# A change to a kernel

A Trainium2 kernel in Tile for eight cores. Each change is traced through the code before it is run; then its result is given, and at the end why.

## The inputs

From the reference program:

~~~python
kernel_name = 'mk_prb_d1_jaxref_r4_6cadab'
~~~

The reference program's inputs, by name, type and shape, before any split over the cores:

~~~text
L0_attn_x: bfloat16 [4, 1024, 512]
L0_attn_Wq_down: bfloat16 [512, 192]
L0_attn_q_norm_w: bfloat16 [192]
L0_attn_Wq_up: bfloat16 [192, 2048]
L0_attn_Wq_pe: bfloat16 [192, 1024]
L0_attn_Wkv_down: bfloat16 [512, 128]
L0_attn_kv_norm_w: bfloat16 [128]
L0_attn_Wkv_up: bfloat16 [128, 2048]
L0_attn_Wk_pe: bfloat16 [512, 64]
L0_attn_k_pe_norm_w: bfloat16 [64]
L0_attn_Wo: bfloat16 [2048, 512]
L0_ffn_weight: bfloat16 [512, 512]
L0_ffn_rram_variation: bfloat16 [512, 512]
~~~

## The kernel

This version passes the check below.

~~~python
import ml_dtypes
import numpy as np
import concourse.bass as bass
from concourse import mybir
from concourse.libnrt import PhysicalAddress, get_dma_mask_from_physical, logical_to_physical_core_id
F32 = mybir.dt.float32
BF16 = mybir.dt.bfloat16
AF = mybir.ActivationFunctionType
ALU = mybir.AluOpType
POOL, SP = mybir.EngineType.Pool, mybir.EngineType.SP
T = 1024
D = 512
H = 16
SCALE = (128 + 64) ** (-0.5)
def input_shard_spec():
    all8 = ("core_a", "core_b", "hbm")
    return {
        "L0_attn_x": (("core_a", "core_b"), None, None),
        "L0_attn_Wq_up": (None, all8),
        "L0_attn_Wo": (all8, None),
        "L0_ffn_weight": (all8, None),
        "L0_ffn_rram_variation": (all8, None),
    }
def _tables():
    inv = (1.0 / np.float32(10000.0) ** (np.arange(0, 64, 2, dtype=np.float32) / np.float32(64))).astype(np.float32)
    pos = np.arange(T, dtype=np.float32)
    fr = np.outer(pos, inv).astype(np.float32)
    emb = np.concatenate([fr, fr], axis=-1)
    cos, sin = np.cos(emb).astype(np.float32), np.sin(emb).astype(np.float32)
    sgn = np.concatenate([-np.ones(32), np.ones(32)]).astype(np.float32)
    nat = np.zeros((2, 128, 2, 4, 64), np.float32)
    csq = np.zeros((2, 128, 512), np.float32)
    mask = np.zeros((2, 128, 2, 64), np.float32)
    for h in range(2):
        p = np.array([256 * j + 128 * b + 64 * h + r for j in range(4) for b in range(2) for r in range(64)])
        csq[h, :64] = cos[p].T
        csq[h, 64:] = sin[p].T
        nat[h, :, 0] = cos[p].reshape(4, 128, 64).transpose(1, 0, 2)
        nat[h, :, 1] = (sin * sgn)[p].reshape(4, 128, 64).transpose(1, 0, 2)
        tri = (np.arange(64)[:, None] <= np.arange(64)[None, :]).astype(np.float32)
        for b in range(2):
            mask[h, 64 * b:64 * b + 64, b] = tri
            mask[h, 64 * (1 - b):64 * (1 - b) + 64, b] = float(h)
    mq = np.full((2, 128, 2, 128), -1e30, np.float32)
    for h in range(2):
        for b in range(2):
            for t in range(b + 1):
                mq[h, 64 * b:64 * b + 64, t] = 0.0 if t < b else (mask[h, :, b].T - 1.0) * 1e30
    bf = ml_dtypes.bfloat16
    packed_mask = np.ascontiguousarray(mask.reshape(2, 128, 128).astype(bf)).view(np.float32)
    own = np.concatenate([nat.reshape(2, 128, 512), csq, packed_mask], axis=2)
    return own, np.eye(128).astype(bf), mq.reshape(2, 128, 256)
def route(arm, rank):
    lg = arm.logical - arm.logical % 8 + rank
    phys = logical_to_physical_core_id(lg, arm.node_id_4, trn_type="TRN2")
    pa = PhysicalAddress.from_phys(phys)
    return pa, get_dma_mask_from_physical(int(arm) % 128, phys)
def engines(mask, first, n):
    es = [e for e in range(16) if mask >> e & 1]
    return sum(1 << e for e in es[first:first + n])
def kernel(tc, ins, outs):
    from contextlib import ExitStack
    nc = tc.nc
    out = outs[0]
    own_np, id_np, mq_np = _tables()
    own_d = nc.inline_tensor(own_np, name="own_tables")
    id_d = nc.inline_tensor(id_np, name="ident")
    mq_d = nc.inline_tensor(mq_np, name="cmask_q")
    nc.scalar.preload_act_table_set("natural_log_exp_and_others")
    with ExitStack() as es:
        cp = es.enter_context(tc.sbuf_pool(name="const", bufs=1))
        ep = es.enter_context(tc.sbuf_pool(name="early", bufs=1))
        ap_ = es.enter_context(tc.sbuf_pool(name="attn", bufs=1))
        psS = es.enter_context(tc.psum_pool(name="psS", bufs=2))
        psG = es.enter_context(tc.psum_pool(name="psG", bufs=4))
        recv = cp.tile([128, 4, 256], BF16, name="recv")
        wqaG = cp.tile([128, 8, 512], BF16, name="wqaG")
        woG = cp.tile([128, 8, 1280], BF16, name="woG")
        every = [cp.tile([128, 8, 512], BF16, name=f"every{j}") for j in range(4)]
        redo = [nc.dram_tensor(f"redo{j}", [128, 8, 512], BF16) for j in range(4)]
        flags = cp.tile([2, 8, 16], F32, name="flags")
        cc = es.enter_context(tc.collective(
            replica_groups=[list(range(8))],
            shared_outs=[recv[:], wqaG[:], woG[:], flags[:]] + [e[:] for e in every + redo], sems=9))
        body(nc, tc, cc, ins, out, cp, ep, ap_, psS, psG, recv, wqaG, woG, every, redo, flags, own_d, id_d, mq_d)
def body(nc, tc, cc, ins, out, cp, ep, ap_, psS, psG, recv, wqaG, woG, every, redo, flags, own_d, id_d, mq_d):
        s_kv, s_wqa, s_wo, s_flag, s_redo, *s_out = cc.sems
        x = ins["L0_attn_x"]
        pid = nc.sync.partition_id()
        half = pid % 2
        xown = cp.tile([128, 4, 512], BF16, name="xown")
        wd = ep.tile([128, 4, 384], BF16, name="wd")
        wkv = ep.tile([128, 2, 128], BF16, name="wkv")
        wqup = ep.tile([128, 2, 256], BF16, name="wqup")
        wo = ep.tile([128, 2, 512], BF16, name="wo")
        fw = ep.tile([64, 512], BF16, name="fw")
        fr = ep.tile([64, 512], BF16, name="fr")
        wper = ep.tile([128, 2, 16, 64], BF16, name="wper", tag="wper")
        wpe = cp.tile([128, 2, 16, 2, 64], BF16, name="wpe")
        ident = cp.tile([128, 128], BF16, name="ident")
        own = cp.tile([128, 1088], F32, name="own")
        nat = own[:, 0:512].rearrange("p (a i d) -> p a i d", a=2, d=64)
        csq = own[:, 512:1024]
        maskt = own[:, 1024:1088].bitcast(BF16).rearrange("p (a d) -> p a d", a=2)
        qnw = cp.tile([128, 2], BF16, name="qnw")
        kvw = cp.tile([128, 1], BF16, name="kvw")
        kpw = cp.tile([128, 64], BF16, name="kpw")
        qnwf = cp.tile([128, 2], F32, name="qnwf")
        kvwf = cp.tile([128, 1], F32, name="kvwf")
        eps = cp.tile([128, 2], F32, name="eps")
        nc.gpsimd.memset(eps[:, 0:1], 1e-5)
        nc.gpsimd.memset(eps[:, 1:2], 1e-6)
        nc.vector.memset(wqup[96:128, :, :], 0.0)
        nc.vector.memset(wpe[96:128, :, :, :, :], 0.0)
        nc.gpsimd.memset(qnw[:], 0.0)
        xo = x[0].rearrange("(j b h r) d -> b h r j d", b=2, h=2, r=64)
        def ld(e, o, i):
            return e.dma_start(o, i)
        ld(nc.scalar, ident[:], id_d[:, :])
        ld(nc.scalar, wqup[0:96], ins["L0_attn_Wq_up"].rearrange("(c p) n -> p c n", p=96))
        ld(nc.scalar, wd[:, :, 128:192], ins["L0_attn_Wk_pe"].rearrange("(k p) n -> p k n", p=128))
        ld(nc.scalar, wd[:, :, 0:128], ins["L0_attn_Wkv_down"].rearrange("(k p) n -> p k n", p=128))
        for b2 in range(2):
            ld(nc.sync, xown[64 * b2:64 * b2 + 64, :, :], xo[b2, bass.ds(half, 1)].squeeze(0))
        ld(nc.sync, wkv[:], ins["L0_attn_Wkv_up"].rearrange("c (a r d) -> r c a d", a=2, r=8)[bass.ds(pid, 1)].squeeze(0))
        ld(nc.sync, wd[:, :, 192:384], ins["L0_attn_Wq_down"].rearrange("(k p) n -> p k n", p=128))
        ld(nc.gpsimd, qnw[0:96], ins["L0_attn_q_norm_w"].rearrange("(c p) -> p c", p=96))
        ld(nc.gpsimd, kvw[:], ins["L0_attn_kv_norm_w"][:].unsqueeze(1))
        ld(nc.gpsimd, kpw[:], ins["L0_attn_k_pe_norm_w"][:].unsqueeze(0).to_broadcast([128, 64]))
        ld(nc.sync, own[:], own_d[bass.ds(half, 1)].squeeze(0))
        ld(nc.sync, wper[0:96], ins["L0_attn_Wq_pe"].rearrange("(c p) (h d) -> p c h d", p=96, d=64))
        ld(nc.sync, wo[:], ins["L0_attn_Wo"].rearrange("(h p) n -> p h n", p=128))
        ld(nc.sync, fw[:], ins["L0_ffn_weight"][:, :])
        ld(nc.sync, fr[:], ins["L0_ffn_rram_variation"][:, :])
        def act_copy(o, i, scale=None):
            if scale is None:
                nc.scalar.copy(o, i)
            else:
                nc.scalar.activation(o, i, AF.Copy, scale=scale)
        def dve_copy(o, i, scale=None):
            if scale is None:
                nc.vector.tensor_copy(o, i)
            else:
                nc.vector.tensor_scalar(o, i, scale, None, ALU.mult)
        cnt = [0]
        def ev(o, i, scale=None):
            cnt[0] += 1
            (act_copy if cnt[0] % 2 else dve_copy)(o, i, scale)
        wkT = ep.tile([128, 2, 128], BF16, name="wkT")
        wqT = ep.tile([128, 4, 128], BF16, name="wqT")
        pt = psG.tile([128, 4, 128], BF16, name="pt", tag="g")
        for i in range(2):
            nc.tensor.transpose(pt[:, i, :], wkv[:, i, :], ident[:])
        act_copy(wkT[:], pt[:, 0:2, :])
        pt = psG.tile([128, 4, 128], BF16, name="pt", tag="g")
        for c in range(2):
            for i in range(2):
                nc.tensor.transpose(pt[:, 2 * c + i, :], wqup[:, c, 128 * i:128 * i + 128], ident[:])
        dve_copy(wqT[:], pt[:])
        pw = psG.tile([128, 512], F32, name="pw", tag="g")
        for i in range(4):
            nc.tensor.matmul(pw[:, 128 * i:128 * i + 128], wqT[:, i, :], wkT[:, 0, :], start=(i == 0), stop=(i == 3))
        wqaS = ep.tile([128, 512], BF16, name="wqaS")
        act_copy(wqaS[:], pw[:])
        cc.remote_dma_broadcast_einops(wqaG[:], wqaS[:], remote_sem=s_wqa, repeat="R p f -> S p R f")
        cc.wait_inc(s_wqa, 16, acquire=[wqaG[:]])
        ckvT = cp.tile([128, 4, 2, 128], BF16, name="ckvT")
        kpeT = cp.tile([128, 4, 2, 128], BF16, name="kpeT")
        cqT = cp.tile([128, 2, 512], BF16, name="cqT")
        ckv1 = cp.tile([128, 4, 2, 130], BF16, name="ckv1")
        kn = ep.tile([128, 4, 64], F32, name="kn")
        stg = ep.tile([128, 4, 256], BF16, name="stg")
        nc.gpsimd.memset(ckv1[:, :, :, 128:130], 1.0)
        mv = ep.tile([128, 4, 2], F32, name="mv")
        lt = ep.tile([128, 4], F32, name="lt")
        rst = ep.tile([128, 4], F32, name="rst")
        ss = ep.tile([128, 4, 3], F32, name="ss")
        lt2 = ep.tile([128, 4, 3], F32, name="lt2")
        rs2 = ep.tile([128, 4, 3], F32, name="rs2")
        cqn = ep.tile([128, 4, 2, 128], BF16, name="cqn")
        nc.gpsimd.memset(cqn[:, :, :, 96:128], 0.0)
        t1 = ep.tile([128, 4, 64], F32, name="t1")
        t2 = ep.tile([128, 4, 64], F32, name="t2")
        kr = stg[:, :, 128:256]
        nc.vector.tensor_copy(qnwf[:], qnw[:])
        nc.vector.tensor_copy(kvwf[:], kvw[:])
        def rms(pd, j, s):
            a, b = ((0, 128), (128, 192), (192, 384))[s]
            sq = ep.tile([128, 192], BF16, name="sqj", tag="sqj", bufs=2)
            nc.scalar.activation(sq[:, 0:b - a], pd[:, a:b], AF.Square, scale=float((b - a) ** -0.5), accum_out=ss[:, j, s:s + 1])
        pds = []
        for q in range(2):
            js = slice(2 * q, 2 * q + 2)
            for j in (2 * q, 2 * q + 1):
                st = ep.tile([128, 6], F32, name="st", tag="st", bufs=4)
                nc.vector.bn_stats(st[:], xown[:, j, :])
                nc.vector.bn_aggr(mv[:, j, :], st[:])
            nc.scalar.activation(lt[:, js], mv[:, js, 1], AF.Ln, bias=eps[:, 0:1])
            nc.scalar.activation(rst[:, js], lt[:, js], AF.Exp, scale=-0.5)
        for q in range(2):
            js = slice(2 * q, 2 * q + 2)
            for j in (2 * q, 2 * q + 1):
                xn = ep.tile([128, 512], BF16, name="xn", tag="xn", bufs=4)
                nc.vector.tensor_scalar(xn[:], xown[:, j, :], mv[:, j, 0:1], rst[:, j:j + 1], ALU.subtract, ALU.mult)
                pt = psS.tile([128, 4, 128], BF16, name="pt", tag="ps")
                for k in range(4):
                    nc.tensor.transpose(pt[:, k, :], xn[:, 128 * k:128 * k + 128], ident[:])
                xT = ep.tile([128, 4, 128], BF16, name="xT", tag="xT", bufs=4)
                ev(xT[:], pt[:])
                pd = psG.tile([128, 512], F32, name="pd", tag="g")
                for k in range(4):
                    nc.tensor.matmul(pd[:, 0:384], xT[:, k, :], wd[:, k, :], start=(k == 0), stop=(k == 3))
                for s in (2, 0, 1):
                    rms(pd, j, s)
                pds.append(pd)
        for q in range(2):
            js = slice(2 * q, 2 * q + 2)
            nc.scalar.activation(lt2[:, js], ss[:, js], AF.Ln, bias=eps[:, 1:2])
            nc.scalar.activation(rs2[:, js], lt2[:, js], AF.Exp, scale=-0.5)
            for j in (2 * q, 2 * q + 1):
                nc.vector.tensor_scalar(cqn[:, j, :, 0:96], pds[j][:, 192:384].rearrange("p (c d) -> p c d", c=2), rs2[:, j, 2:3], None, ALU.mult)
            pt = psS.tile([128, 2, 2, 128], BF16, name="pt", tag="ps")
            for c in range(2):
                for t in range(2):
                    nc.tensor.transpose(pt[:, c, t, :], cqn[:, 2 * q + t, c, :], ident[:])
            for c in range(2):
                (act_copy if c else dve_copy)(cqT[:, c, 256 * q:256 * q + 256], pt[:, c].rearrange("p a b -> p (a b)"), qnwf[:, c:c + 1])
            for j in (2 * q, 2 * q + 1):
                act_copy(stg[:, j, 0:128], pds[j][:, 0:128], rs2[:, j, 0:1])
                nc.vector.scalar_tensor_tensor(kn[:, j, :], pds[j][:, 128:192], rs2[:, j, 1:2], kpw[:], ALU.mult, ALU.mult)
        nc.vector.tensor_tensor(t1[:], kn[:], nat[:, 0], ALU.mult)
        nc.gpsimd.tensor_tensor(t2[:, :, 0:32], kn[:, :, 32:64], nat[:, 1, :, 0:32], ALU.mult)
        nc.gpsimd.tensor_tensor(t2[:, :, 32:64], kn[:, :, 0:32], nat[:, 1, :, 32:64], ALU.mult)
        nc.vector.tensor_tensor(kr[:, :, 0:64], t1[:], t2[:], ALU.add)
        nc.vector.tensor_copy(kr[:, :, 64:96], kr[:, :, 32:64])
        nc.vector.tensor_scalar(kr[:, :, 96:128], kr[:, :, 0:32], -1.0, None, ALU.mult)
        for arm in tc.SwitchCoreId([POOL], n=256):
            pa, msk = route(arm, arm.logical % 8 ^ 1)
            cc.remote_dma_fused([
                bass.RemoteDMATransfer(
                    dma_engine_mask=engines(msk, 8 * b2, 8),
                    srcs=[stg[64 * b2:64 * b2 + 64]],
                    dsts=[bass.Dst(recv[64 * (1 - b2):64 * (1 - b2) + 64], rid=pa.rid, pnc=pa.pnc, write_sem=s_kv.sem)],
                    alu_op=bass.HOSTGEN_ALU_COPY)
                for b2 in range(2)])
        cc.wait_inc(s_kv, 16, acquire=[recv[:]])
        for dd in range(2):
            (nc.gpsimd if dd else nc.vector).tensor_copy(wpe[0:96, :, :, dd, :], wper[0:96])
        def key_side(src, b0):
            for b2 in range(2):
                p = 64 * (b2 ^ b0)
                nc.vector.tensor_copy(ckv1[p:p + 64, :, b2, 0:128], src[p:p + 64, :, 0:128])
            for dst, lo, sc in ((ckvT, 0, kvwf[:, 0:1]), (kpeT, 128, None)):
                pt = psS.tile([128, 4, 2, 64], BF16, name="pt", tag="ps")
                for j in range(4):
                    nc.tensor.transpose(pt[:, j].rearrange("p a b -> p (a b)"), src[:, j, lo:lo + 128], ident[:])
                for b2 in range(2):
                    p = 64 * (b2 ^ b0)
                    ev(dst[:, :, b2, p:p + 64], pt[:, :, b2 ^ b0, :], sc)
        qa = cp.tile([128, 16, 512], BF16, name="qa")
        qp = cp.tile([128, 16, 512], BF16, name="qp")
        def qproj(h, pool=psG, tag="g"):
            pa_ = pool.tile([128, 512], F32, name="pqa", tag=tag)
            pp = pool.tile([128, 512], F32, name="pqp", tag=tag)
            for c in range(2):
                nc.tensor.matmul(pa_[:], wqaG[:, h // 2, 256 * c + 128 * (h % 2):256 * c + 128 * (h % 2) + 128], cqT[:, c, :],
                                 start=(c == 0), stop=(c == 1))
            for c in range(2):
                nc.tensor.matmul(pp[:], wpe[:, c, h].rearrange("p a b -> p (a b)"), cqT[:, c, :], start=(c == 0), stop=(c == 1))
            nc.scalar.copy(qa[:, h, :], pa_[:])
            return nc.vector.tensor_tensor(qp[:, h, :], pp[:], csq, ALU.mult).ins
        qproj(0)
        qproj(1)
        key_side(stg, 0)
        for h in range(2, 6):
            qproj(h)
        woS = ep.tile([128, 1280], BF16, name="woS")
        wr = ep.tile([128, 512], BF16, name="wr")
        nc.gpsimd.memset(wr[64:128, :], 0.0)
        pw = psS.tile([128, 1024], F32, name="ps", tag="ps")
        for e in range(2):
            nc.tensor.matmul(pw[:, 512 * e:512 * e + 512], wkT[:, 1, :], wo[:, e, :], start=True, stop=True)
        ev(woS[:, 0:1024], pw[:], kvwf[:, 0:1])
        fa = ep.tile([64, 512], F32, name="fa")
        fb = ep.tile([64, 512], F32, name="fb")
        nc.vector.tensor_scalar(fa[:], fw[:], 0.2, 0.6, ALU.is_gt, ALU.mult)
        nc.vector.tensor_scalar(fb[:], fw[:], -0.2, -0.6, ALU.is_lt, ALU.mult)
        nc.gpsimd.tensor_tensor(fa[:], fa[:], fb[:], ALU.add)
        nc.gpsimd.tensor_tensor(wr[0:64, :], fa[:], fr[:], ALU.add)
        pt = psG.tile([128, 4, 128], BF16, name="pt", tag="g")
        for c in range(4):
            nc.tensor.transpose(pt[:, c, :], wr[:, 128 * c:128 * c + 128], ident[:])
        ev(woS[:, 1024:1280].rearrange("p (a b) -> p a b", b=64), pt[:, :, 0:64])
        cc.remote_dma_broadcast_einops(woG[:], woS[:], remote_sem=s_wo, repeat="R p f -> S p R f")
        cc.wait_inc(s_wo, 16, acquire=[woG[:]])
        key_side(recv, 1)
        for h in range(6, 10):
            qproj(h)
        xqT = cp.tile([128, 4, 512], BF16, name="xqT")
        thr = ep.tile([128, 2, 4], F32, name="thr")
        std = ep.tile([128, 4], F32, name="std")
        def ffn_x():
            nc.scalar.activation(std[:], lt[:], AF.Exp, scale=0.5)
            nc.vector.scalar_tensor_tensor(thr[:, 0], std[:], 0.33, mv[:, :, 0], ALU.mult, ALU.add)
            nc.vector.scalar_tensor_tensor(thr[:, 1], std[:], -0.33, mv[:, :, 0], ALU.mult, ALU.add)
        def ffn_tr(j):
            lo = ep.tile([128, 512], BF16, name="xlo", tag="xlo", bufs=2)
            xq = ep.tile([128, 512], BF16, name="xq", tag="xq", bufs=2)
            nc.vector.tensor_scalar(lo[:], xown[:, j, :], thr[:, 1, j:j + 1], None, ALU.is_lt)
            nc.vector.scalar_tensor_tensor(xq[:], xown[:, j, :], thr[:, 0, j:j + 1], lo[:], ALU.is_gt, ALU.subtract)
            pt = psG.tile([128, 4, 128], BF16, name="pt", tag="g")
            for c in range(4):
                nc.tensor.transpose(pt[:, c, :], xq[:, 128 * c:128 * c + 128], ident[:])
            ev(xqT[:, :, 128 * j:128 * j + 128], pt[:], 0.5)
        NDG = 3
        pdg = [cp.tile([128, 2, 4, 128], BF16, name=f"pdg{i}") for i in range(NDG)]
        for t in pdg:
            nc.gpsimd.memset(t[:, 1, :, 0:64], 0.0)
        dgc = [0]
        r_all = cp.tile([128, 4, 16], F32, name="r_all")
        ones = cp.tile([128, 128], BF16, name="ones")
        nc.gpsimd.memset(ones[:], 1.0)
        def scores(j, g, c):
            ps = psS.tile([128, 1024], F32, name="ps", tag="ps")
            qs = qa[:, 4 * g:4 * g + 4, 128 * j:128 * j + 128]
            qs2 = qp[:, 4 * g:4 * g + 4, 128 * j:128 * j + 128]
            last = c == j
            for s in range(2):
                if last and s == 1:
                    o = ps[:, 512:768]
                    a, b = qs[:, :, 64:128], qs2[:, :, 64:128]
                else:
                    o = ps[:, 512 * s:512 * s + 512]
                    a, b = qs, qs2
                nc.tensor.matmul(o, ckvT[:, c, s, :], a, start=True, stop=False)
                nc.tensor.matmul(o, kpeT[:, c, s, :], b, start=False, stop=True)
            if not last:
                P = ap_.tile([128, 2, 4, 128], BF16, name="P", tag="P", bufs=4)
                nc.scalar.activation(P[:].rearrange("p a b c -> p (a b c)"), ps[:], AF.Exp, scale=SCALE)
            else:
                P = pdg[dgc[0] % NDG]
                dgc[0] += 1
                nc.scalar.activation(P[:, 0].rearrange("p b c -> p (b c)"), ps[:, 0:512], AF.Exp, scale=SCALE)
                nc.scalar.activation(P[:, 1, :, 64:128], ps[:, 512:768].rearrange("p (b c) -> p b c", c=64), AF.Exp, scale=SCALE)
                for s in range(2):
                    m = maskt[:, s].unsqueeze(1).to_broadcast([128, 4, 64])
                    nc.vector.tensor_tensor(P[:, s, :, 64 * s:64 * s + 64], P[:, s, :, 64 * s:64 * s + 64], m, ALU.mult)
            return P
        def pv(j, g, c, P, po):
            for s in range(2):
                kt = 2 * c + s
                for hh in range(4):
                    nc.tensor.matmul(po[hh // 2][:, (hh % 2) * 129:(hh % 2) * 129 + 129], P[:, s, hh, :], ckv1[:, c, s, 0:129],
                                     start=(kt == 0 and hh % 2 == 0), stop=(kt == 2 * j + 1 and hh % 2 == 1))
        def norm(j, g, po):
            on = ap_.tile([128, 4, 128], BF16, name="on", tag="on", bufs=3)
            for e in range(2):
                pv4 = po[e][:, 0:258].rearrange("p (b c) -> p b c", c=129)
                r = r_all[:, j, 4 * g + 2 * e:4 * g + 2 * e + 2]
                nc.vector.reciprocal(r, pv4[:, :, 128])
                nc.vector.tensor_tensor(on[:, 2 * e:2 * e + 2, :], pv4[:, :, 0:128], r.unsqueeze(2).to_broadcast([128, 2, 128]), ALU.mult)
            return on
        def otrans(on):
            pt = psG.tile([128, 4, 128], BF16, name="pt", tag="g")
            for hh in range(4):
                nc.tensor.transpose(pt[:, hh, :], on[:, hh, :], ident[:])
            oT = ap_.tile([128, 4, 128], BF16, name="oT", tag="oT", bufs=4)
            ev(oT[:], pt[:])
            return oT
        def oproj(j, g, oT, pm):
            for hh in range(4):
                nc.tensor.matmul(pm[:], oT[:, hh, :], woG[:, (4 * g + hh) // 2, 512 * (hh % 2):512 * (hh % 2) + 512], start=(g == 0 and hh == 0), stop=False)
        def residual(j, pm):
            for k in range(4):
                nc.tensor.matmul(pm[:], xqT[:, k, 128 * j:128 * j + 128], woG[:, :, 1024 + 64 * k:1088 + 64 * k], start=False, stop=(k == 3))
            res = ap_.tile([128, 512], BF16, name="res", tag="res", bufs=2)
            nc.vector.tensor_tensor(res[:], pm[:], xown[:, j, :], ALU.add)
            return res
        def finish(j, pm):
            res = residual(j, pm)
            ev_t = every[j]
            for arm in tc.SwitchCoreId([POOL, SP], n=256):
                rank = arm.logical % 8
                pa, msk = route(arm, 0)
                cc.remote_dma(ev_t[:, rank, :], res[:], remote_sem=s_out[j], pid=pa.pnc, routing_id=pa.rid,
                              dma_engine_mask=engines(msk, 0, 8))
                if rank == 0:
                    cc.wait_inc(s_out[j], 64, acquire=[ev_t[:]])
                    store(j, ev_t)
        def store(j, src):
            orr = out.rearrange("b (j b2 h r) d -> j b2 h r b d", b2=2, h=2, r=64)
            e4 = src[:].rearrange("p (b h) d -> p b h d", h=2)
            for b2 in range(2):
                for h in range(2):
                    eng = nc.sync if h else nc.gpsimd
                    eng.dma_start(orr[j, b2, h], e4[64 * b2:64 * b2 + 64, :, h, :])
        R_LO, R_HI = 1e-20, 1e20
        def guard_flag():
            g1 = cp.tile([128, 64], BF16, name="g1")
            g2 = cp.tile([128, 64], BF16, name="g2")
            rf = r_all[:].rearrange("p a b -> p (a b)")
            nc.vector.tensor_scalar(g1[:], rf, R_LO, None, ALU.is_gt)
            nc.vector.scalar_tensor_tensor(g2[:], rf, R_HI, g1[:], ALU.is_lt, ALU.mult)
            pf = psG.tile([128, 512], F32, name="pf", tag="g")
            nc.tensor.matmul(pf[:, 0:64], ones[:], g2[:], start=True, stop=True)
            tot = cp.tile([2, 1], F32, name="tot")
            nc.vector.tensor_reduce(tot[:], pf[0:2, 0:64], mybir.AxisListType.X, ALU.add)
            flag = cp.tile([2, 16], F32, name="flag")
            nc.vector.tensor_scalar(flag[:], tot[:].to_broadcast([2, 16]), -1.0, 8192.0, ALU.mult, ALU.add)
            cc.remote_dma_broadcast_einops(flags[:], flag[:], remote_sem=s_flag, repeat="R p f -> S p R f")
            cc.wait_inc(s_flag, 16, acquire=[flags[:]])
        def guard_reg():
            bad = cp.tile([2, 1], mybir.dt.int32, name="bad")
            nc.vector.tensor_reduce(bad[:], flags[:, :, 0], mybir.AxisListType.X, ALU.max)
            return nc.values_load(bad[0:1, 0:1], min_val=0, max_val=8192)
        def redo_attention():
            mq = ep.tile([128, 256], F32, name="mq")
            nc.sync.dma_start(mq[:], mq_d[bass.ds(half, 1)].squeeze(0))
            sm = ep.tile([128, 1024], F32, name="sm", tag="wper")
            mx = cp.tile([128, 4], F32, name="mx")
            for j in range(4):
                nk = 256 * (j + 1)
                pm = psG.tile([128, 512], F32, name="pm", tag="g")
                for h in range(16):
                    ps = psS.tile([128, 1024], F32, name="ps", tag="ps")
                    for lo in range(0, nk, 512):
                        n = min(512, nk - lo)
                        for i, (q, k) in enumerate(((qa, ckvT), (qp, kpeT))):
                            nc.tensor.matmul(ps[:, lo:lo + n], q[:, h, 128 * j:128 * j + 128],
                                             k[:].rearrange("p a b c -> p (a b c)")[:, lo:lo + n], start=(i == 0), stop=(i == 1))
                    if j:
                        nc.vector.tensor_copy(sm[:, 0:nk - 256], ps[:, 0:nk - 256])
                    nc.vector.tensor_tensor(sm[:, nk - 256:nk], ps[:, nk - 256:nk], mq[:], ALU.add)
                    nc.vector.tensor_reduce(mx[:, 0:1], sm[:, 0:nk], mybir.AxisListType.X, ALU.max)
                    nc.vector.tensor_scalar(mx[:, 1:2], mx[:, 0:1], -SCALE, None, ALU.mult)
                    P = ap_.tile([128, 8, 128], BF16, name="Pr", tag="P", bufs=4)
                    nc.scalar.activation(P[:].rearrange("p a b -> p (a b)")[:, 0:nk], sm[:, 0:nk], AF.Exp, scale=SCALE,
                                         bias=mx[:, 1:2], accum_out=mx[:, 2:3])
                    nc.vector.reciprocal(mx[:, 3:4], mx[:, 2:3])
                    po = psG.tile([128, 512], F32, name="po", tag="g")
                    PT = ap_.tile([128, 8, 128], BF16, name="PT", tag="P", bufs=4)
                    for i in range(0, 2 * j + 2, 2):
                        pt = psG.tile([128, 4, 128], BF16, name="pt", tag="g")
                        for e in range(2):
                            nc.tensor.transpose(pt[:, e, :], P[:, i + e, :], ident[:])
                        dve_copy(PT[:, i:i + 2, :], pt[:, 0:2, :])
                    for i in range(2 * j + 2):
                        nc.tensor.matmul(po[:, 0:128], PT[:, i, :], ckv1[:, i // 2, i % 2, 0:128], start=(i == 0), stop=(i == 2 * j + 1))
                    on = ap_.tile([128, 4, 128], BF16, name="on", tag="on", bufs=3)
                    nc.vector.tensor_scalar(on[:, 0, :], po[:, 0:128], mx[:, 3:4], None, ALU.mult)
                    pt = psG.tile([128, 4, 128], BF16, name="pt", tag="g")
                    nc.tensor.transpose(pt[:, 0, :], on[:, 0, :], ident[:])
                    dve_copy(on[:, 1, :], pt[:, 0, :])
                    nc.tensor.matmul(pm[:], on[:, 1, :], woG[:, h // 2, 512 * (h % 2):512 * (h % 2) + 512], start=(h == 0), stop=False)
                res = residual(j, pm)
                cc.remote_dma_broadcast_einops(redo[j][:], res[:], remote_sem=s_redo, repeat="R p f -> S p R f")
            cc.wait_inc(s_redo, 64, acquire=[e[:] for e in redo])
            for j in range(4):
                store(j, redo[j])
        units = [(j, g) for j in (3, 2, 1, 0) for g in range(4)]
        chunks = [(j, g, c) for (j, g) in units for c in range(j + 1)]
        for h in range(10, 16):
            late = qproj(h)
        with tc.issue_after(late):
            ffn_x()
        Ps = {}
        pos = {}
        pms = {}
        pend = []
        Ps[chunks[0]] = scores(*chunks[0])
        for n, ch in enumerate(chunks):
            j, g, c = ch
            if n + 1 < len(chunks):
                Ps[chunks[n + 1]] = scores(*chunks[n + 1])
            if c == 0:
                pos[(j, g)] = [psG.tile([128, 512], F32, name="po", tag="g") for _ in range(2)]
            pv(j, g, c, Ps.pop(ch), pos[(j, g)])
            if j == 3 and g == 2:
                with tc.issue_after(late):
                    ffn_tr(c)
            if c == j:
                pend.append((j, g, norm(j, g, pos.pop((j, g)))))
            if n == len(chunks) - 1:
                guard_flag()
            while pend and ((c >= 1 or j == 0) and pend[0][:2] != (j, g) or n == len(chunks) - 1):
                jj, gg, onn = pend.pop(0)
                oT = otrans(onn)
                if gg == 0:
                    pms[jj] = psG.tile([128, 512], F32, name="pm", tag="g")
                oproj(jj, gg, oT, pms[jj])
                if gg == 3:
                    finish(jj, pms.pop(jj))
        bad = guard_reg()
        with tc.If(bad > 0):
            redo_attention()
~~~

## The check

Each version is built for the chip and then run in the instruction-level simulator with its race detector on. The run must end, and the outputs must be finite and agree with the reference within bounds. A version can fail by a data race, a semaphore race, a deadlock, NaN or inf, wrong values, a read of memory that it has not written, or a refusal by the build. The simulator fills memory that was never written with NaN and refuses most reads of bytes that still belong to an earlier tile. Tile gives a tile its slot at its first write; tiles of one tag take their slots in the order in which the code first writes them, while other ready work may be reordered; a deadlock over slots is found when the kernel is built. The race detector takes semaphore waits and drains, with what follows from them, as order. Queue order serves between TensorE's matmuls and transposes, except in the row-tile case below; on another engine it does not order a compute instruction's write after an earlier compute instruction's read, whatever the distance. It also counts as data races, when nothing orders them, two engines on one PSUM bank and 32-partition quadrant, reads included; two matmuls from different row tiles of one tiling mode into one bank and quadrant; and two Pool instructions in which different Q7 cores both read or both write the same 16 partitions, the cores being counted from each operand's start partition. A wait on an engine's compute instruction covers its earlier compute instructions. Most reads of SBUF or PSUM bytes last written under another tensor's name are refused, padding included.

## Change 1, to the kernel above

~~~diff
--- before.py
+++ after.py
@@ -76,15 +76,19 @@
         recv = cp.tile([128, 4, 256], BF16, name="recv")
         wqaG = cp.tile([128, 8, 512], BF16, name="wqaG")
         woG = cp.tile([128, 8, 1280], BF16, name="woG")
-        every = [cp.tile([128, 8, 512], BF16, name=f"every{j}") for j in range(4)]
+        every = [cp.tile([128, 8, 512 if j < 4 else 256], BF16, name=f"every{j}") for j in range(1, 6)]
+        every.insert(0, None)
         redo = [nc.dram_tensor(f"redo{j}", [128, 8, 512], BF16) for j in range(4)]
         flags = cp.tile([2, 8, 16], F32, name="flags")
         cc = es.enter_context(tc.collective(
             replica_groups=[list(range(8))],
-            shared_outs=[recv[:], wqaG[:], woG[:], flags[:]] + [e[:] for e in every + redo], sems=9))
+            shared_outs=[recv[:], wqaG[:], woG[:], flags[:]] + [e[:] for e in every[1:] + redo], sems=10))
         body(nc, tc, cc, ins, out, cp, ep, ap_, psS, psG, recv, wqaG, woG, every, redo, flags, own_d, id_d, mq_d)
 def body(nc, tc, cc, ins, out, cp, ep, ap_, psS, psG, recv, wqaG, woG, every, redo, flags, own_d, id_d, mq_d):
-        s_kv, s_wqa, s_wo, s_flag, s_redo, *s_out = cc.sems
+        s_kv, s_wqa, s_wo, s_flag, s_redo, s_l0, s_l1, *s_out = cc.sems
+        s_out = [None] + s_out
+        s_last = [s_l0, s_l1]
+        lastb = every[4:6]
         x = ins["L0_attn_x"]
         pid = nc.sync.partition_id()
         half = pid % 2
@@ -132,6 +136,11 @@
         ld(nc.sync, wo[:], ins["L0_attn_Wo"].rearrange("(h p) n -> p h n", p=128))
         ld(nc.sync, fw[:], ins["L0_ffn_weight"][:, :])
         ld(nc.sync, fr[:], ins["L0_ffn_rram_variation"][:, :])
+        warm = ep.tile([128, 512], BF16, name="warm", tag="xn", bufs=4)
+        nc.vector.memset(warm[:], 0.0)
+        pwm = psS.tile([128, 1024], F32, name="ps", tag="ps")
+        for _ in range(18):
+            nc.tensor.matmul(pwm[:, 0:512], warm[:, 0:128], warm[:], start=True, stop=True)
         def act_copy(o, i, scale=None):
             if scale is None:
                 nc.scalar.copy(o, i)
@@ -367,33 +376,40 @@
             oT = ap_.tile([128, 4, 128], BF16, name="oT", tag="oT", bufs=4)
             ev(oT[:], pt[:])
             return oT
-        def oproj(j, g, oT, pm):
+        def ffn_mm(j, pm, c0, c1):
+            f = woG[:, :, 1024:1280].rearrange("p r (k o) -> p k r o", k=4)
+            for k in range(4):
+                nc.tensor.matmul(pm[:, c0:c1], xqT[:, k, 128 * j:128 * j + 128], f[:, k, c0 // 64:c1 // 64, :], start=(k == 0), stop=False)
+        def oproj(j, g, oT, pm, c0, c1):
             for hh in range(4):
-                nc.tensor.matmul(pm[:], oT[:, hh, :], woG[:, (4 * g + hh) // 2, 512 * (hh % 2):512 * (hh % 2) + 512], start=(g == 0 and hh == 0), stop=False)
-        def residual(j, pm):
-            for k in range(4):
-                nc.tensor.matmul(pm[:], xqT[:, k, 128 * j:128 * j + 128], woG[:, :, 1024 + 64 * k:1088 + 64 * k], start=False, stop=(k == 3))
-            res = ap_.tile([128, 512], BF16, name="res", tag="res", bufs=2)
-            nc.vector.tensor_tensor(res[:], pm[:], xown[:, j, :], ALU.add)
-            return res
-        def finish(j, pm):
-            res = residual(j, pm)
-            ev_t = every[j]
+                nc.tensor.matmul(pm[:, c0:c1], oT[:, hh, :], woG[:, (4 * g + hh) // 2, 512 * (hh % 2) + c0:512 * (hh % 2) + c1],
+                                 start=False, stop=(g == 3 and hh == 3))
+        res_t = {}
+        def residual(j, pm, c0=0, c1=512):
+            if c0 == 0:
+                res_t[j] = ap_.tile([128, 512], BF16, name="res", tag="res", bufs=2)
+            r = res_t[j] if c1 - c0 == 512 else ap_.tile([128, c1 - c0], BF16, name="resh", tag=f"res{c0}", bufs=1)
+            nc.vector.tensor_tensor(r[:], pm[:, c0:c1], xown[:, j, c0:c1], ALU.add)
+            return r
+        def finish(j, pm, c0=0, c1=512, dst=None, sem=None):
+            res = residual(j, pm, c0, c1)
+            dst = every[j] if dst is None else dst
+            sem = s_out[j] if sem is None else sem
             for arm in tc.SwitchCoreId([POOL, SP], n=256):
                 rank = arm.logical % 8
                 pa, msk = route(arm, 0)
-                cc.remote_dma(ev_t[:, rank, :], res[:], remote_sem=s_out[j], pid=pa.pnc, routing_id=pa.rid,
+                cc.remote_dma(dst[:, rank, :], res[:], remote_sem=sem, pid=pa.pnc, routing_id=pa.rid,
                               dma_engine_mask=engines(msk, 0, 8))
                 if rank == 0:
-                    cc.wait_inc(s_out[j], 64, acquire=[ev_t[:]])
-                    store(j, ev_t)
-        def store(j, src):
+                    cc.wait_inc(sem, 64, acquire=[dst[:]])
+                    store(j, dst, c0, c1)
+        def store(j, src, c0=0, c1=512):
             orr = out.rearrange("b (j b2 h r) d -> j b2 h r b d", b2=2, h=2, r=64)
             e4 = src[:].rearrange("p (b h) d -> p b h d", h=2)
             for b2 in range(2):
                 for h in range(2):
                     eng = nc.sync if h else nc.gpsimd
-                    eng.dma_start(orr[j, b2, h], e4[64 * b2:64 * b2 + 64, :, h, :])
+                    eng.dma_start(orr[j, b2, h][:, :, c0:c1], e4[64 * b2:64 * b2 + 64, :, h, :])
         R_LO, R_HI = 1e-20, 1e20
         def guard_flag():
             g1 = cp.tile([128, 64], BF16, name="g1")
@@ -421,6 +437,7 @@
             for j in range(4):
                 nk = 256 * (j + 1)
                 pm = psG.tile([128, 512], F32, name="pm", tag="g")
+                ffn_mm(j, pm, 0, 512)
                 for h in range(16):
                     ps = psS.tile([128, 1024], F32, name="ps", tag="ps")
                     for lo in range(0, nk, 512):
@@ -451,7 +468,7 @@
                     pt = psG.tile([128, 4, 128], BF16, name="pt", tag="g")
                     nc.tensor.transpose(pt[:, 0, :], on[:, 0, :], ident[:])
                     dve_copy(on[:, 1, :], pt[:, 0, :])
-                    nc.tensor.matmul(pm[:], on[:, 1, :], woG[:, h // 2, 512 * (h % 2):512 * (h % 2) + 512], start=(h == 0), stop=False)
+                    nc.tensor.matmul(pm[:], on[:, 1, :], woG[:, h // 2, 512 * (h % 2):512 * (h % 2) + 512], start=False, stop=(h == 15))
                 res = residual(j, pm)
                 cc.remote_dma_broadcast_einops(redo[j][:], res[:], remote_sem=s_redo, repeat="R p f -> S p R f")
             cc.wait_inc(s_redo, 64, acquire=[e[:] for e in redo])
@@ -485,11 +502,16 @@
             while pend and ((c >= 1 or j == 0) and pend[0][:2] != (j, g) or n == len(chunks) - 1):
                 jj, gg, onn = pend.pop(0)
                 oT = otrans(onn)
+                last = jj == 0
+                parts = ((0, 256), (256, 512)) if last else ((0, 512),)
                 if gg == 0:
-                    pms[jj] = psG.tile([128, 512], F32, name="pm", tag="g")
-                oproj(jj, gg, oT, pms[jj])
-                if gg == 3:
-                    finish(jj, pms.pop(jj))
+                    pms[jj] = [psG.tile([128, 512], F32, name="pm", tag="g") for _ in parts]
+                    for pm, (c0, c1) in zip(pms[jj], parts):
+                        ffn_mm(jj, pm, c0, c1)
+                for e, (pm, (c0, c1)) in enumerate(zip(pms[jj], parts)):
+                    oproj(jj, gg, oT, pm, c0, c1)
+                    if gg == 3:
+                        finish(jj, pm, c0, c1, *((lastb[e], s_last[e]) if last else ()))
         bad = guard_reg()
         with tc.If(bad > 0):
             redo_attention()
~~~

### Trace

1. Hunks in order.
 - Buffers: `every` becomes `[None, every1..every5]`. Indices 1-3 are [128, 8, 512] and 4-5 are [128, 8, 256]. `shared_outs` takes `every[1:] + redo`, with `sems=10`.
 - Unpack: adds `s_l0`, `s_l1`, `s_out = [None] + s_out`, `s_last`, and `lastb = every[4:6]`.
 - Warm-up: `warm` under tag "xn" (ep), `pwm` under tag "ps" (psS), and 18 matmuls.
 - `ffn_mm` is new: it reads `xqT` and `woG` columns 1024-1279 and opens the group in `pm`. `oproj` gets a column range and `start=False`.
 - `residual` loses its matmuls and gains tags `res0`, `res256`. `finish` and `store` gain column ranges, a target and a semaphore.
 - `redo_attention`: `ffn_mm(j, pm, 0, 512)` comes before the head loop, and `stop` moves to h == 15.
 - Main loop: `pms[jj]` is a list. For jj == 0 it holds two psG tiles of 256 used columns each. `ffn_mm` runs at gg == 0.

2. Semaphore count. Five old names plus `s_l0` and `s_l1` make 7, leaving 3 of 10 for `*s_out`; with `None` in front, indices 1-3 are valid. `every` has six entries, so `lastb` is `[every4, every5]`. `finish` for j = 0 gets `lastb[e], s_last[e]`, so `every[0]` and `s_out[0]` are never touched. Does each wait still see 64? Each new semaphore gets one `remote_dma` per core, eight senders on the same `engines(msk, 0, 8)`, as one of the old j semaphores did. The 128-partition shape is the same and only the row length halves. Both waits read `cc.wait_inc(sem, 64, ...)`, each on a semaphore of its own. This closes.

3. Shapes of the halves. `dst[:, rank, :]` is [128, 256], and `resh` is [128, 256]. In `store`, `e4[64*b2:64*b2+64, :, h, :]` is [64, 4, 256] and `orr[j, b2, h][:, :, c0:c1]` is [64, 4, 256]. The two halves write disjoint columns of `out`. With c0 == 0 and c1 == 256, `res_t[0]` is created but never written, so it takes no slot by the first-write rule; the data goes to tag `res0`. Growth is 1 KiB per partition; `every` stays at 3 x 8 + 2 x 4 = 32 KiB. Space is no concern from so small a growth.

4. Warm-up. `nc.vector.memset(warm[:], 0.0)` precedes the 18 reads, under the same name. `pwm[:, 0:512]` is one 2 KiB bank, and all matmuls have `start=True`. They are TensorE writes from one row tile, so queue order serves. psS is 2 x 2 banks and psG is 4, filling eight banks as before. Nobody reads `pwm`; its slot frees after the last matmul. Five tiles share the four "xn" slots; the fourth `xn` waits for those matmuls, which need only the memset. This closes.

5. PSUM accumulation. In `pm`, `start=(k == 0)` in `ffn_mm` covers c0:c1, and all later matmuls have `start=False`. The Trainium skill's PSUM page says a `first_mm` matmul clears bits for the whole bank in the quadrants written, then overwrites its own columns. `pm` holds a bank alone, so no other open group is disturbed. For the second half of j = 0, `pm[:, 256:512]` is a different tile in another bank. `f` is [128, 4, 8, 64]; with c0 = 256, `f[:, k, 4:8, :]` supplies 256 columns in order 64r + o, matching the old `woG[:, :, 1024 + 64 * k:...]`. The arithmetic is right.

6. psG slots near the end. At (0,1): two `po` tiles, then `norm` frees them, then `pt` for (0,0), then two `pm`. At (0,2): two `pm` and two `po` fill the four slots; `pt` waits for `norm`, which needs nothing later. At (0,3): `pf` and `pt` follow the released `po` pair, beside two `pm`. No cycle appears.

7. Moving the FFN product to the front of the group raises a question: is `xqT` written before `ffn_mm` first reads it? The writer is `ev(xqT[:, :, 128 * j:128 * j + 128], pt[:], 0.5)` in `ffn_tr(j)`. It is called only by `if j == 3 and g == 2: ... ffn_tr(c)`, a line the diff leaves alone. The chunk list begins (3,0,0..3) at n = 0-3, (3,1,0..3) at n = 4-7, and (3,2,0..3) at n = 8-11. So `ffn_tr(0)` is traced at n = 8 and `ffn_tr(3)` at n = 11.

8. The first read. At n = 3 (c == j), `pend` gets (3,0), but `pend[0][:2] != (j, g)` is false. At n = 4, c = 0 and j = 3, so `c >= 1 or j == 0` is false. At n = 5, (3,1,1): c >= 1 and (3,0) != (3,1), so (3,0) is popped. `gg == 0`, so `ffn_mm(3, pm, 0, 512)` is traced there. It reads `xqT[:, k, 384:512]` for k = 0-3. The only writer of those columns, `ffn_tr(3)`, comes six chunks later.

9. Could anything put the write first? Dependencies follow the access history, so a read traced before the write gives the later write a write-after-read edge, not the reverse. `tc.issue_after(late)` only adds edges that hold `ffn_tr` behind the last `qproj`; it does not pull it ahead of n = 5. No memset of `xqT` exists, and `xqT` has its only slot under its own default tag in `cp`. At n = 5 not even one column of `xqT` has been written. In the old code `residual(3)` ran at gg == 3, popped at (2,0) c = 1, n = 17, after n = 11, so the old reads were covered. The suspicion becomes a finding: bytes never written are read by TensorE on every schedule.

10. Other units. `ffn_mm(2)` is at the pop of (2,0), during (2,1); j = 1 and j = 0 come later still. All follow n = 11, so only j = 3 is affected. In `redo_attention`, `xqT` is complete before `ffn_mm`, and `stop=(h == 15)` ends the group.

11. Weighing. Semaphores, shapes, PSUM bits, slots and the warm-up close. The one fault is step 8: `ffn_mm(3, ...)` at chunk (3,1,1) consumes `xqT` before any `ffn_tr`, and it is certain. The simulator would meet it as a read of unwritten memory, before NaN could travel through `pm` to an output. A builder that refuses a read of a tile with no slot yet is the second possibility. The forecast is a failure by a read of never-written memory.

Verdict before the run: it reads memory that it has not written, or goes out of bounds (chance of passing: 3 in 100).

### Result

The version read memory that it had not written, or went out of bounds.

~~~text
concourse.bass_interp.WorkerFailure: Worker process crashed during simulation: 4 (exit code 1)
Worker 4 raised RuntimeError: Attempt to read data for sbuf tensor xqT_750 (id: 81) accessed memory that's uninitialized
~~~

## Trying a fix

Step 8 found it: the message's `xqT_750`, uninitialized on worker 4, is the `xqT` that `ffn_mm(3, ...)` reads at n = 5, before any `ffn_tr`. The repair must trace all four `ffn_tr` calls earlier, while keeping the FFN product in front; unit (3, 0) does so.

~~~diff
--- before.py
+++ after.py
@@ -493,5 +493,5 @@
                 pos[(j, g)] = [psG.tile([128, 512], F32, name="po", tag="g") for _ in range(2)]
             pv(j, g, c, Ps.pop(ch), pos[(j, g)])
-            if j == 3 and g == 2:
+            if j == 3 and g == 0:
                 with tc.issue_after(late):
                     ffn_tr(c)
~~~

`ffn_tr(0)` to `ffn_tr(3)` now fall at n = 0 to 3, after `ffn_x()` and before the first `ffn_mm` at n = 5. In `psG` the unit (3, 0) holds two `po` tiles and no `pm`, so each `pt` has a free slot. The edges to `late` point backwards only. What remains is a fault hidden so far, perhaps in the split sends of j = 0, whose counts agree on paper. A pass is likely. Chance of passing: 88 in 100.

The patched version passed the check.

The run confirms that `xqT` is written before its first read and that no hidden fault stops the split sends of j = 0; the patched version was not run on a chip. The patch cures the fault and keeps the whole change. It moves more than the repair had to: only `ffn_tr(3)` must be traced before n = 5, since `ffn_mm(3, ...)` reads only columns 384 to 511 of `xqT`, and the columns of `ffn_tr(0)` to `ffn_tr(2)` are first read from n = 20 on. It gives up only the old place of the `ffn_tr` calls among the chunks of (3, 2). Calling all four right after `ffn_x()` would mend the order too (not run).

## Why change 1 failed

Dependencies follow code order: a write traced after a read waits for that read, and never supplies it. This comes from the way accesses are tracked, and the refusal comes from the check. Before the change the product stood in `residual(j, pm)`, called at `gg == 3`, after all four `ffn_tr` calls. A chip would be harmed (not run): TensorE would multiply whatever bytes SBUF held into `pm`, and so into j = 3's output rows.

The trace in hindsight. The forecast was right. Steps 7 to 9 decided it, and their chunk counts, n = 17 included, recount correctly.

The result settles the doubt of step 11, since the simulator, not the build, refused.

To carry over. When an instruction is moved earlier in the code, as here a product from the end of a PSUM accumulation group to its start, recount in code order where each of its operands is first written, particularly when the writer hangs on an untouched loop condition such as `g == 2`.
